# A change to a kernel

A Trainium2 kernel in raw Bass for eight cores. Each change is traced through the code before it is run; then its result is given, and at the end why.

## The inputs

From the reference program:

~~~python
kernel_name = 'mk_adaln_d1_jaxref_r8_c58ec4'
~~~

The reference program's inputs, by name, type and shape, before any split over the cores:

~~~text
L0_attn_x: float32 [8, 512, 128]
L0_attn_wq: float32 [1024, 128]
L0_attn_wk: float32 [1024, 128]
L0_attn_wv: float32 [1024, 128]
L0_attn_wo: float32 [128, 1024]
L0_ffn_g_shared: float32 [128]
L0_ffn_W1_s: float32 [2, 128, 512]
L0_ffn_b1_s: float32 [2, 512]
L0_ffn_W2_s: float32 [2, 512, 128]
L0_ffn_b2_s: float32 [2, 128]
L0_ffn_g_routed: float32 [128]
L0_ffn_W1_r: float32 [8, 128, 512]
L0_ffn_b1_r: float32 [8, 512]
L0_ffn_W2_r: float32 [8, 512, 128]
L0_ffn_b2_r: float32 [8, 128]
L0_ffn_centroids: float32 [128, 8]
L0_c: float32 [8, 128]
L0_wmod: float32 [128, 768]
~~~

## The kernel

This version passes the check below. Parts that the changes do not touch are left out, as marked.

~~~python
from contextlib import ExitStack
import concourse.bass as bass
from concourse import mybir
F32 = mybir.dt.float32
F32R = mybir.dt.float32r
ACT = mybir.ActivationFunctionType
ALU = mybir.AluOpType
AX = mybir.AxisListType
CORES = 8
P = 128
SEQ, C = 512, 128
CHUNKS, DH = 16, 64
PAIRS = CHUNKS // 2
GT = SEQ // CHUNKS
NPOS = GT * CHUNKS
GROUPS = SEQ // GT
QUADS, GQ = SEQ // P, P // GT
IT = NPOS // P
KQ = GQ * IT
TILES = QUADS * KQ
E_S, E_R, HID = 2, 8, 512
E = E_S + E_R
HT = HID // P
TOPK = 2
EPS_LN = 1e-5
EPS_RMS = float(2.0 ** -23)
EULER = 2.718281828459045
RING_S, RING_T, RING_P = 3, 2, 6
RING_H, RING_G, RING_Y, RING_W = 2, 4, 5, 2
EARLY = 7
T_LAG = 5
QK_AT, V_AT, Y_AT = ((1, 3, 8, 11), (0, 3, 8, 11), (0, 3, 8, 11)), ((6, 14),) * 3, (13, 15, 15, 15)
QK_OUT, QK_LO, V_OUT = 0, 1, 0
PV_AT = (13, 13, 13, 13, 17, 17, 17, 17)
O_AT = 18
TAIL, LAST_TAIL = 32, 77
LAST_PV, LAST_O, LAST_Y = (70, 73), 73, 75
LAST = 97
HALF_SEQ = SEQ // 2
E_HALVED = 6
HALF_TWO = (0, HALF_SEQ)
UNITS = ([(e, h, t, HALF_SEQ) for t in HALF_TWO for e in range(E_HALVED) for h in range(HT)]
         + [(e, h, 0, SEQ) for e in range(E_HALVED, E - 1) for h in range(HT)]
         + [(E - 1, h, t, HALF_SEQ) for t in HALF_TWO for h in range(HT)])
NU, NA = len(UNITS), E_HALVED * HT
MOD_AT, MOD_STEP, WARM, KEEP_WARM = 2, 2, 6, 1
SPLIT_PLAN = ((9, 33), (34, 38), (39, 43), (44, 45), (46, 48), (49, 51), (52, 53), (54, 56), (68, 73), (82, 83), (84, 88))
SPLIT_SLOTS = [k for first, last in SPLIT_PLAN for k in range(first, last)]
COPY_BEHIND = (1, 2, 5)
FIRST_V_AT, X_AT, Z_AT = (2, 4), 3, 9
GAINS_AT, CENT_AT = (5, 6, 7, 8, 9, 10, 11, 12), 19
A_AT = (66, 67, 69, 70, 70, 74, 74, 77, 78, 78, 78, 79, 79, 80, 81, 81, 82, 82, 82, 82, 85, 85, 87, 89, 90, 90, 91, 91, 94, 94,
        94, 95, 96)
ROUTE_STEP = 13
W2_LAG, END = 4, 9
GATES_AT = 31
SUMS = 1 + E_R
SUM_AT = (34, 48, 51, 52, 53, 56, 63, 65, 69, 74)
BACK_AT = 70
def end_of(n):
    e = min(n + 1, E - 1)
    return max(u for u in range(NU) if UNITS[u][0] == e and (n != SUMS - 1 or UNITS[u][2] == 0))
def sum_of(e):
    return max(0, e - E_S + 1)
def chain(eng, sem):
    seen = [0]
    def link(ins):
        seen[0] += 1
        ins.then_inc(sem, 1)
        eng.wait_ge(sem, seen[0])
    return link
def program(nc, dram):
    with ExitStack() as ctx:
        sem = lambda name: ctx.enter_context(nc.semaphore(name))
        sb = lambda name, shape, dt=F32: ctx.enter_context(nc.sbuf_tensor("t_" + name, shape, dt))
        psum = lambda name: ctx.enter_context(nc.psum_tensor(name, [P, 512], F32))
# ... lines 77 to 91 left out
        Q, KH, KL = (sb(name, [P, 2, GQ, NPOS], F32R) for name in ("Q", "KH", "KL"))
        V = sb("V", [P, 2, GQ, IT, DH])
        prob = sb("prob", [P, RING_P, NPOS])
        PT = sb("PT", [P, GQ, IT, NPOS])
        O = sb("O", [P, PAIRS, P])
# ... lines 97 to 105 left out
        gates = nc.dram_tensor("gates", (E_R, SEQ), F32, kind="Internal").ap()
        GH, GL = KH[:, 1], KL[:, 1]
        acc = PT[:, 3, 3, :]
        def part(n):
            return PT[:, n // IT, n % IT, :]
        w_late = (Q[:, 0], KH[:, 0], KL[:, 0])
        W_PARTS = ("w1H", "w1L", "w2H", "w2L")
        def weights(name, e):
            return w_early[name][:, e, :] if e < EARLY else w_late[e - EARLY][:, W_PARTS.index(name), :]
        bank_s = [psum("bank_s%d" % i) for i in range(RING_S)]
        bank_t = [psum("bank_t%d" % i) for i in range(RING_T)]
        bank_o, bank_qkv, bank_yu = psum("bank_o"), psum("bank_qkv"), psum("bank_yu")
        VW = IT * DH
        ps_y, ps_u = bank_yu[:, 0:C], bank_yu[:, C:2 * C]
        first_k, first_q = (bank_s[0], bank_s[1], bank_s[2], bank_qkv), (bank_yu, bank_o)
        first_v = (bank_t[1][:, 0:VW], bank_t[1][:, VW:2 * VW], bank_o[:, 0:VW], bank_o[:, VW:2 * VW])
        ps_mod, ps_modT, ps_z = bank_yu, bank_t[1][:, 0:2 * P], (bank_t[0], bank_t[0], bank_o, bank_o)
        bank_h, bank_y = (bank_s[0], bank_s[1]), (bank_t[0], bank_t[1], bank_o, bank_s[2], bank_qkv)
        bank_x, bank_back = bank_yu, (bank_yu, bank_t[0])
        c_loaded, small_loaded = sem("c_loaded"), sem("small_loaded")
        wmod_loaded = [sem("wmod_loaded%d" % i) for i in range(2)]
        x_loaded = [sem("x_loaded%d" % q) for q in range(QUADS)]
        wk_loaded = [sem("wk_loaded%d" % i) for i in range(2)]
        wq_loaded, hq_ready, wv_loaded, wo_loaded = sem("wq_loaded"), sem("hq_ready"), sem("wv_loaded"), sem("wo_loaded")
        expert_loaded = [sem("expert_loaded%d" % i) for i in range(RING_W)]
        const_ready, zero_ready, exp_c, silu_ready, modT_done, modT_ready, mod_done, mod_out, wo_ready = map(sem, (
            "const_ready", "zero_ready", "exp_c", "silu_ready", "modT_done", "modT_ready", "mod_done", "mod_out", "wo_ready"))
        mv_ready, rstd_ready, z_ready, zT_done, h_ready = map(sem, (
            "mv_ready", "rstd_ready", "z_ready", "zT_done", "h_ready"))
        first_k_done, qk_done, part_hi, part_lo, k_copied, v_done, first_v_ready, v_ready = map(sem, (
            "first_k_done", "qk_done", "part_hi", "part_lo", "k_copied", "v_done", "first_v_ready", "v_ready"))
        s_done, max_done, exp_done, rden_done, p_scaled, t_done, t_out, pv_done, o_dve, o_act, y_done = map(sem, (
            "s_done", "max_done", "exp_done", "rden_done", "p_scaled", "t_done", "t_out", "pv_done", "o_dve", "o_act",
            "y_done"))
        x_new, mv2_ready, rstd2_ready, u_ready, ms_ready, rr_ready, un_ready, x_out = map(sem, (
            "x_new", "mv2_ready", "rstd2_ready", "u_ready", "ms_ready", "rr_ready", "un_ready", "x_out"))
        unT_done, un_hi, un_lo, logit_done, logit_out, score_exp, cent_ready = map(sem, (
            "unT_done", "un_hi", "un_lo", "logit_done", "logit_out", "score_exp", "cent_ready"))
        w_split, h_done, g_ready, g_hi, g_lo, w2_done, y_gated, acc_done = map(sem, (
            "w_split", "h_done", "g_ready", "g_hi", "g_lo", "w2_done", "y_gated", "acc_done"))
        gate_ready, gT_done, gT_out, gate_out, back_done, res_ready, stored = map(sem, (
            "gate_ready", "gT_done", "gT_out", "gate_out", "back_done", "res_ready", "stored"))
        gates_stored, gate_loaded = sem("gates_stored"), [sem("gate_loaded%d" % i) for i in range(2)]
        dve_chain, pool_chain = sem("dve_chain"), sem("pool_chain")
        HALF = (slice(0, DH), slice(DH, P))
        def wait(eng, s, count):
            if count > 0:
                eng.wait_ge(s, count)
        def by_group(rows, bank):
            return bank[rows, :].rearrange("p (c g t) -> p c g t", c=4, g=GQ)
        def into_groups(buf, rows, par, half, odd):
            v = buf[rows, par, :, :].rearrange("p g (c o t) -> p o c g t", o=2, t=GT)
            return v[:, odd, 4 * half:4 * half + 4]
        def o_half(m, p, odd):
            slot = (2 * p + m) % GQ
            return (O[HALF[odd], :, slot * GT:(slot + 1) * GT],
                    bank_o[HALF[m], :].rearrange("p (c o t) -> p o c t", o=2, t=GT)[:, odd])
        def qk_bank(quad, f):
            return first_q[f - 2] if quad == 0 else bank_qkv
        def v_bank(quad, slot):
            return first_v[slot] if quad == 0 else bank_qkv[:, slot % 2 * VW:(slot % 2 + 1) * VW]
        def tail_quad(k, offset):
            if k == LAST_TAIL + offset:
                return QUADS - 1
            q, r = divmod(k - TAIL - offset, KQ)
            return q if r == 0 and 0 <= q < QUADS - 1 else None
        def out_pair(k):
            if k == LAST_O:
                return GROUPS // 2 - 1
            p, r = divmod(k - O_AT, 8)
            return p if r == 0 and 0 <= p < GROUPS // 2 - 1 else None
        def units_at(k):
            return [u for u, at in enumerate(A_AT) if at == k]
        def y_bank(s, t0):
            return bank_y[(s + (s == SUMS - 1 and t0 > 0)) % RING_Y]
        def g_buffer(u):
            return prob[:, (TILES + u % RING_G) % RING_P, 0:UNITS[u][3]]
        LATE_UNITS = range(len(A_AT), NU + END)
        def pe_qk(pe, quad, f):
            w, half = (wk, wq)[f // 2], f % 2
            if quad == 0:
                pe.wait_ge(wq_loaded, 16)
            else:
                if quad > 1 or f > 1:
                    pe.wait_ge(v_ready, GQ * (quad - 1) + f - f % 2)
                if f % 2:
                    pe.wait_ge(part_lo, 2 * (4 * quad + f))
            pe.wait_ge(*((h_ready, quad + 1) if f < 2 else (hq_ready, quad + 1)))
            for c in range(4):
                pair = 4 * half + c
                mm = pe.matmul(qk_bank(quad, f)[:, c * P:(c + 1) * P], w[:, pair * P:(pair + 1) * P], (hT, hTq)[f // 2][:, quad, :],
                               start=True, stop=True)
            mm.then_inc(qk_done, 1)
        def pe_first_k(pe, n):
            half, odd = divmod(n, 2)
            if odd == 0:
                pe.wait_ge(wk_loaded[half], 16)
            pe.wait_ge(h_ready, 1)
            for c in range(4):
                chunk = 2 * (4 * half + c) + odd
                for m in range(2):
                    mm = pe.matmul(first_k[n][HALF[m], c * P:(c + 1) * P], wk[:, chunk * DH:(chunk + 1) * DH],
                                   hT[:, 0, :], start=True, stop=True, tile_position=(0, m * DH))
            mm.then_inc(first_k_done, 1)
        def pe_v(pe, quad, slot):
            if quad == 0 and slot == 0:
                pe.wait_ge(wv_loaded, 16)
            if quad == 0 and slot == 2:
                pe.wait_ge(part_lo, 8)
            if quad and slot % 2 == 0:
                pe.wait_ge(part_lo, 2 * (4 * quad + slot) + 4)
            rows = wv[:].rearrange("p (a c d) -> p c a d", c=4, d=DH)
            for c in range(4):
                mm = pe.matmul(v_bank(quad, slot)[c * GT:(c + 1) * GT, :], hT[:, quad, slot * GT:(slot + 1) * GT],
                               rows[:, c], start=True, stop=True, tile_position=(0, c * GT))
            mm.then_inc(v_done, 1)
        def pe_score(pe, k):
            if k < TILES:
                quad, kq = divmod(k, KQ)
                par, slot, i = quad % 2, kq // IT, k % IT
                if k == 0:
                    pe.wait_ge(part_lo, 6)
                if k == 2:
                    pe.wait_ge(part_lo, 8)
                if quad and kq == 0:
                    pe.wait_ge(part_lo, 8 * (quad + 1))
                    pe.wait_ge(k_copied, 64 * quad)
                wait(pe, exp_done, k - RING_S + 1)
                for part in (KH, KL):
                    mm = pe.matmul(bank_s[k % RING_S][:], Q[:, par, slot, i * P:(i + 1) * P], part[:, par, slot, :],
                                   start=(part is KH), stop=(part is KL))
                mm.then_inc(s_done, 1)
        def pe_turn(pe, k):
            kt = k - T_LAG
            if 0 <= kt < TILES:
                if kt == 0:
                    pe.wait_ge(h_ready, 2)
                if kt == 1:
                    pe.wait_ge(first_v_ready, 2)
                pe.wait_ge(p_scaled, kt + 1)
                wait(pe, t_out, kt - RING_T + 1)
                for a in range(IT):
                    mm = pe.transpose(bank_t[kt % RING_T][:, a * P:(a + 1) * P],
                                      prob[:, kt % RING_P, a * P:(a + 1) * P], ident[:])
                mm.then_inc(t_done, 1)
        def pe_values(pe, k):
            quad, kq = divmod(k, KQ)
            if quad + 1 < QUADS and kq in V_AT[quad]:
                for slot in range(2):
                    pe_v(pe, quad + 1, 2 * V_AT[quad].index(kq) + slot)
        def pe_products(pe, k):
            for j, at in enumerate(PV_AT):
                p, r = divmod(k - at, 8)
                if r == 0 and 0 <= p < GROUPS // 2 - 1:
                    pe_pv(pe, p, j)
                if k == LAST_PV[j // IT]:
                    pe_pv(pe, GROUPS // 2 - 1, j)
        def pe_project(pe, k):
            quad, kq = divmod(k, KQ)
            if quad + 1 < QUADS and kq in QK_AT[quad]:
                pe_qk(pe, quad + 1, QK_AT[quad].index(kq))
        def pe_out(pe, k):
            quad, kq = k // KQ - 1, k % KQ
            last = k == LAST_Y
            if last:
                quad = QUADS - 1
            elif not (kq in Y_AT and 0 <= quad < QUADS - 1):
                return
            if last or kq == Y_AT[0]:
                pe.wait_ge(o_dve, 4 * (quad + 1))
# ... lines 276 to 284 left out
        def pe_tail(pe, k):
# ... lines 286 to 291 left out
            if quad is not None:
                if quad == 0:
                    pe.wait_ge(cent_ready, 1)
                pe.wait_ge(un_lo, quad + 1)
                cols = slice(quad * P, (quad + 1) * P)
                for n, (un, ce) in enumerate(((unH, centH), (unL, centH), (unH, centL))):
                    mm = pe.matmul(ps_u[:, 0:E_R], un[:, cols], ce[:], start=(n == 0), stop=(n == 2),
                                   skip_group_check=True)
                mm.then_inc(logit_done, 1)
        def pe_slot(pe, k):
            pe_values(pe, k)
            pe_score(pe, k)
            pe_turn(pe, k)
            pe_out(pe, k)
            pe_project(pe, k)
            pe_products(pe, k)
            pe_tail(pe, k)
            for u in units_at(k):
                pe_unit(pe, u)
        def pe_pv(pe, p, j):
            half, a = divmod(j, IT)
            cols = slice(half * NPOS // 2, (half + 1) * NPOS // 2)
            if a == 0:
                pe.wait_ge(t_out, 8 * p + IT + 2 * (half + 1))
            if j == 0:
                pe.wait_ge(*((v_ready, 2 * p + 2 - GQ) if p > 1 else (first_v_ready, GQ)))
                pe.wait_ge(h_ready, QUADS)
                wait(pe, o_dve, 2 * p)
                wait(pe, o_act, 2 * p)
            for m in range(2):
                g = 2 * p + m
                mm = pe.matmul(bank_o[HALF[m], cols], V[:, (g // GQ) % 2, g % GQ, a, :], PT[:, g % GQ, a, cols],
                               start=(a == 0), stop=(a == IT - 1), tile_position=(0, m * DH), skip_group_check=True)
            if j == 7:
                mm.then_inc(pv_done, 1)
        def pe_unit(pe, u):
# ... lines 328 to 347 left out
            if 0 <= v < NU:
                e, h, t0, n = UNITS[v]
                s = sum_of(e)
                first = h == 0 and (s or e == 0)
                closes = h == HT - 1 and (s or e == E_S - 1)
                if v == 0:
                    pe.wait_ge(t_out, TILES)
                if first and s == 2 and t0 == 0:
                    pe.wait_ge(o_act, 2 * (GROUPS // 2))
                    pe.wait_ge(o_dve, 2 * (GROUPS // 2))
                if first and t0 == 0:
                    wait(pe, y_gated, s - RING_Y + 1)
                elif first and s == SUMS - 1:
                    wait(pe, y_gated, s - RING_Y + 2)
                if h == 0:
                    pe.wait_ge(w_split, 2 * e + 2)
                pe.wait_ge(g_lo, v + 1)
                for n_pass, (w, g) in enumerate((("w2H", GH), ("w2H", GL), ("w2L", GH))):
                    mm = pe.matmul(y_bank(s, t0)[:, t0:t0 + n], weights(w, e)[:, h * P:(h + 1) * P],
                                   g[:, v % RING_G, 0:n], start=bool(first and n_pass == 0),
                                   stop=bool(closes and n_pass == 2), skip_group_check=True)
                mm.then_inc(w2_done, 1)
        def back_at(q):
            return bank_back[q // 2][:, q % 2 * P:(q % 2 + 1) * P]
        def pe_back(pe, half):
            if half == 0:
                pe.wait_ge(gT_out, 1)
                pe.wait_ge(acc_done, E_R - 2)
                pe.wait_ge(y_gated, SUMS - 1)
            for n, rows in enumerate((acc, part(SUMS - 2), part(SUMS - 1))):
                if n == 2:
                    pe.wait_ge(y_gated, SUMS + half)
                for q in range(2 * half, 2 * half + 2):
                    mm = pe.matmul(back_at(q), rows[:, q * P:(q + 1) * P], ident[:], start=(n == 0 and q % 2 == 0),
                                   stop=(n == 2), is_transpose=True, skip_group_check=True)
            mm.then_inc(back_done, 1)
        def act_qk(act, quad, f):
            for odd in range(2):
                act.wait_ge(qk_done, 4 * quad + f - 1)
                act.activation(into_groups((KH, Q)[f // 2], HALF[0], quad % 2, f % 2, odd),
                               by_group(HALF[odd], qk_bank(quad, f)), ACT.Copy).then_inc(part_hi, 1)
        def act_score(act, k):
            if k < TILES:
                act.wait_ge(max_done, k + 1)
                wait(act, t_done, k - RING_P + 1)
                r = k % RING_P
                act.activation(prob[:, r, :], bank_s[k % RING_S][:], ACT.Exp, bias=nmax[:, r:r + 1],
                               accum_out=den[:, r:r + 1]).then_inc(exp_done, 1)
        def act_project(act, k):
            quad, kq = divmod(k - QK_OUT, KQ)
            if 0 <= quad and quad + 1 < QUADS and kq in QK_AT[quad]:
                act_qk(act, quad + 1, QK_AT[quad].index(kq))
        def act_turn(act, k):
            kt = k - T_LAG
            if 0 <= kt < TILES:
                g, i = divmod(kt, IT)
                act.wait_ge(t_done, kt + 1)
                if i == 0:
                    wait(act, pv_done, g // 2 - 1)
                act.activation(PT[:, g % GQ, :, i * P:(i + 1) * P],
                               bank_t[kt % RING_T][:].rearrange("p (a q) -> p a q", a=IT), ACT.Copy).then_inc(t_out, 1)
        def act_out(act, k):
            p = out_pair(k)
            if p is not None:
                act.wait_ge(pv_done, p + 1)
                wait(act, y_done, p // 2)
                for odd in range(2):
                    o, sums = o_half(1, p, odd)
                    act.activation(o, sums, ACT.Copy).then_inc(o_act, 1)
        def act_first_k(act, n):
            act.wait_ge(first_k_done, n + 1)
            act.activation(into_groups(KH, slice(0, P), 0, *divmod(n, 2)), by_group(slice(0, P), first_k[n]), ACT.Copy
                           ).then_inc(part_hi, 1)
        def act_first_v(act, slot):
            act.wait_ge(v_done, slot - slot % 2 + 2)
            act.activation(V[:, 0, slot, :, :], v_bank(0, slot).rearrange("p (a d) -> p a d", d=DH), ACT.Copy
                           ).then_inc(first_v_ready, 1)
        def act_slot(act, k):
            act_out(act, k)
            act_turn(act, k)
            act_project(act, k)
            act_score(act, k)
            quad = tail_quad(k, 3)
            if quad is not None:
                act.wait_ge(u_ready, quad + 1)
                act.activation(sq[:], uq[:], ACT.Square, accum_out=ms[:]).then_inc(ms_ready, 1)
            quad = tail_quad(k, 7)
            if quad is not None:
                act.wait_ge(unT_done, quad + 1)
                act.activation(unH[:, quad * P:(quad + 1) * P], ps_u, ACT.Copy).then_inc(un_hi, 1)
            if k == TILES + 1:
                act.preload_act_table_set("gelu_and_others")
            for u in units_at(k):
                act_unit(act, u)
        def act_unit(act, u):
# ... lines 443 to 447 left out
                wait(act, g_lo, u - RING_G + 1)
                b = e * HT + h
                act.activation(g_buffer(u), bank_h[u % RING_H][:, 0:n], ACT.Gelu, bias=b1[:, b:b + 1]
                               ).then_inc(g_ready, 1)
            v = u - 1
            if 0 <= v < NU:
                n = UNITS[v][3]
                if v == 0:
                    act.wait_ge(s_done, TILES)
                wait(act, w2_done, v - RING_G + 1)
                act.wait_ge(g_ready, v + 1)
                act.activation(GH[:, v % RING_G, 0:n], g_buffer(v), ACT.Copy).then_inc(g_hi, 1)
            if u == GATES_AT + 1:
                act.wait_ge(gT_done, 1)
                act.activation(gT[0:E_R, :], bank_x[0:E_R, :], ACT.Copy).then_inc(gT_out, 1)
        def dve_qk(dve, quad, f, odd):
            dve.wait_ge(part_hi, 2 * (4 * quad + f) + odd + 1)
            hi, lo = ((KH, KL), (Q, Q))[f // 2]
            dve.tensor_tensor(into_groups(lo, HALF[f // 2], quad % 2, f % 2, odd), by_group(HALF[odd], qk_bank(quad, f)),
                              into_groups(hi, HALF[0], quad % 2, f % 2, odd), ALU.subtract).then_inc(part_lo, 1)
        def dve_first_k(dve, n):
            dve.wait_ge(part_hi, n + 1)
            dve.tensor_tensor(into_groups(KL, slice(0, P), 0, *divmod(n, 2)), by_group(slice(0, P), first_k[n]),
                              into_groups(KH, slice(0, P), 0, *divmod(n, 2)), ALU.subtract).then_inc(part_lo, 1)
        def dve_v(dve, quad, slot):
            dve.wait_ge(v_done, GQ * quad + slot - slot % 2 + 2)
            wait(dve, pv_done, 2 * (quad - 2) + slot // 2 + 1)
            dve.tensor_copy(V[:, quad % 2, slot, :, :], v_bank(quad, slot).rearrange("p (a d) -> p a d", d=DH)
                            ).then_inc(v_ready, 1)
        def dve_slot(dve, link, k):
            p = out_pair(k)
            if p is not None:
                dve.wait_ge(pv_done, p + 1)
                wait(dve, y_done, p // 2)
                for odd in range(2):
                    o, sums = o_half(0, p, odd)
                    dve.tensor_copy(o, sums).then_inc(o_dve, 1)
            if k < TILES:
                r = k % RING_P
                dve.wait_ge(s_done, k + 1)
                dve.tensor_reduce(nmax[:, r:r + 1], bank_s[k % RING_S][:], AX.X, ALU.max, negate=True
                                  ).then_inc(max_done, 1)
            quad, kq = divmod(k - V_OUT, KQ)
            if 0 <= quad and quad + 1 < QUADS and kq in V_AT[quad]:
                for slot in range(2):
                    dve_v(dve, quad + 1, 2 * V_AT[quad].index(kq) + slot)
            quad, kq = divmod(k - QK_LO, KQ)
            if 0 <= quad and quad + 1 < QUADS and kq in QK_AT[quad]:
                for odd in range(2):
                    dve_qk(dve, quad + 1, QK_AT[quad].index(kq), odd)
            if 1 <= k <= TILES:
                r = (k - 1) % RING_P
                dve.wait_ge(exp_done, k)
                dve.reciprocal(rden[:, r:r + 1], den[:, r:r + 1]).then_inc(rden_done, 1)
            dve_tail(dve, link, k)
            for u in units_at(k):
                dve_unit(dve, u)
        def dve_tail(dve, link, k):
# ... lines 506 to 514 left out
            if quad is not None:
                dve.wait_ge(rstd2_ready, quad + 1)
                link(dve.tensor_scalar(uq[:], xq[:], mv2[:, 0:1], rstd2[:], ALU.subtract, ALU.mult))
                link(dve.tensor_tensor(uq[:], uq[:], mod[:, 2, :], ALU.mult))
                dve.tensor_tensor(uq[:], uq[:], mod[:, 1, :], ALU.add).then_inc(u_ready, 1)
# ... lines 520 to 525 left out
            if quad is not None:
                cols = slice(quad * P, (quad + 1) * P)
                dve.wait_ge(un_hi, quad + 1)
                dve.tensor_tensor(unL[:, cols], ps_u, unH[:, cols], ALU.subtract).then_inc(un_lo, 1)
            quad = tail_quad(k, 10)
            if quad is not None:
# ... lines 532 to 559 left out
        def dve_unit(dve, u):
            v = u - 1
            if 0 <= v < NU:
                n = UNITS[v][3]
                dve.wait_ge(g_hi, v + 1)
                dve.tensor_tensor(GL[:, v % RING_G, 0:n], g_buffer(v), GH[:, v % RING_G, 0:n], ALU.subtract
                                  ).then_inc(g_lo, 1)
            if u in SUM_AT:
                n = SUM_AT.index(u)
                s, cols = min(n, SUMS - 1), slice(0, SEQ)
                if n >= SUMS - 1:
                    cols = slice((n - SUMS + 1) * HALF_SEQ, (n - SUMS + 2) * HALF_SEQ)
                dve.wait_ge(w2_done, end_of(n) + 1)
                out, y = part(s)[:, cols], y_bank(s, cols.start)[:, cols]
# ... lines 574 to 580 left out
        def dve_back(dve, half):
            quads = slice(2 * half, 2 * half + 2)
            dve.wait_ge(back_done, half + 1)
            dve.tensor_tensor(x[:, quads, :], bank_back[half][:, 0:HALF_SEQ].rearrange("p (q c) -> p q c", c=C),
                              x[:, quads, :], ALU.add).then_inc(res_ready, 1)
# ... lines 586 to 608 left out
        def split_step(pool, i):
            e, step = divmod(i, 5)
            w1, w2 = raw[:, e % RING_W, 0, :], raw[:, e % RING_W, 1, :]
            if e == EARLY and step == 0:
                pool.wait_ge(s_done, (QUADS - 1) * KQ)
            if step == 0:
# ... lines 615 to 619 left out
            if step == 2:
                pool.tensor_tensor(weights("w1L", e), w1, weights("w1H", e), ALU.subtract).then_inc(w_split, 1)
            if step == 3:
                split_link(pool.tensor_scalar(weights("w2H", e), w2, 1.0, 0.0, ALU.mult, ALU.add))
            if step == 4:
                pool.tensor_tensor(weights("w2L", e), w2, weights("w2H", e), ALU.subtract).then_inc(w_split, 1)
        pool_links = []
        def split_link(ins):
            pool_links[0](ins)
# ... lines 629 to 653 left out
        def load_expert(eng, e):
            w1, w2, i = ("w1s", "w2s", e) if e < E_S else ("w1r", "w2r", e - E_S)
            done = expert_loaded[e % RING_W]
            eng.dma_start(raw[:, e % RING_W, 0, :], dram[w1][i]).then_inc(done, 16)
            eng.dma_start(raw[:, e % RING_W, 1, :].rearrange("p (h c) -> p h c", h=HT),
                          dram[w2][i].rearrange("(h p) c -> p h c", p=P)).then_inc(done, 16)
        def copy_keys(sp, quad):
            for half in range(2):
                for buf, ready in ((KH, part_hi), (KL, part_lo)):
                    sp.wait_ge(ready, 2 * (4 * quad + half) + 2)
                    cols = slice(8 * half * GT, 8 * (half + 1) * GT)
                    sp.dma_start(buf[HALF[1], quad % 2, :, cols].bitcast(F32),
                                 buf[HALF[0], quad % 2, :, cols].bitcast(F32)).then_inc(k_copied, 16)
        block = ctx.enter_context(nc.Block())
        @block.sync
        def _(sp):
            xr = dram["x"].rearrange("(q p) c -> p q c", p=P)
            sp.dma_start(x[:, 0, :], xr[:, 0, :]).then_inc(x_loaded[0], 16)
            for i in range(2):
                cols = slice(i * 4 * P, (i + 1) * 4 * P)
                sp.dma_start(wk[:, cols], dram["wkT"][:, cols]).then_inc(wk_loaded[i], 16)
            sp.dma_start(wq[:], dram["wqT"]).then_inc(wq_loaded, 16)
# ... lines 676 to 695 left out
            for i in range(2):
                half = slice(i * QUADS // 2, (i + 1) * QUADS // 2)
                sp.wait_ge(res_ready, i + 1)
                sp.dma_start(out[:, half, :], x[:, half, :]).then_inc(stored, 16)
            sp.wait_ge(stored, 32)
        @block.tensor
        def _(pe):
# ... lines 703 to 714 left out
                pe.matmul(bank_s[0][:, 0:P], uq[:], uq[:], start=True, stop=True)
            for n in range(4):
                pe_first_k(pe, n)
            for f in range(2, 4):
                pe_qk(pe, 0, f)
            pe.wait_ge(z_ready, 2)
            pe.transpose(ps_z[1][:, P:2 * P], hT[:, 1, :], ident[:]).then_inc(zT_done, 1)
            for k in range(LAST):
                pe_slot(pe, k)
                if k == Z_AT:
                    pe.wait_ge(z_ready, QUADS)
                    pe.wait_ge(first_v_ready, GQ)
                    for q in range(2, QUADS):
                        mm = pe.transpose(ps_z[q][:, q * P:(q + 1) * P], hT[:, q, :], ident[:])
                    mm.then_inc(zT_done, 1)
                if k in FIRST_V_AT:
                    for slot in range(2):
                        pe_v(pe, 0, 2 * FIRST_V_AT.index(k) + slot)
                if k == MOD_AT:
                    pe.wait_ge(wmod_loaded[1], 16)
                    pe.matmul(ps_mod[:], scB[:], wmod[:, 2 * C:6 * C], start=True, stop=True).then_inc(mod_done, 1)
                if k == MOD_AT + MOD_STEP:
                    pe.wait_ge(mod_out, 1)
                    pe.matmul(ps_mod[:, 0:1], wmod[:, 5 * C:6 * C], scB[:, 0:1], start=True, stop=True).then_inc(mod_done, 1)
            for u in LATE_UNITS:
                if u == BACK_AT:
                    pe_back(pe, 0)
                pe_unit(pe, u)
            pe_back(pe, 1)
        @block.scalar
        def _(act):
            act.preload_act_table_set("exp_and_others")
            act.dma_start(cT[:], dram["cT"]).then_inc(c_loaded, 16)
            act.dma_start(wmod[:, 0:2 * C], dram["wmod"][:, 0:2 * C]).then_inc(wmod_loaded[0], 16)
            act.wait_ge(c_loaded, 16)
            act.activation(ec[:], cT[:], ACT.Exp, scale=-1.0).then_inc(exp_c, 1)
            act.wait_ge(modT_ready, 1)
            def modulated(q):
                act.wait_ge(zT_done, min(q, 2) + 1)
                act.activation(hT[:, q, :], ps_z[q][:, q * P:(q + 1) * P], ACT.Identity, scale=modT[:, 1:2],
                               bias=modT[:, 0:1]).then_inc(h_ready, 1)
            modulated(0)
            for n in range(4):
                act_first_k(act, n)
            for f in range(2, 4):
                act_qk(act, 0, f)
            modulated(1)
            for k in range(LAST):
                act_slot(act, k)
                if k in FIRST_V_AT:
                    for slot in range(2):
                        act_first_v(act, 2 * FIRST_V_AT.index(k) + slot)
                if k == Z_AT:
                    for q in range(2, QUADS):
                        modulated(q)
                if k == MOD_AT:
                    act.wait_ge(mod_done, 1)
                    act.activation(mod[:].rearrange("p k c -> p (k c)"), ps_mod[:], ACT.Copy).then_inc(mod_out, 1)
                if k == MOD_AT + MOD_STEP:
                    act.wait_ge(mod_done, 2)
                    act.activation(modT[:, 2:3], ps_mod[:, 0:1], ACT.Copy).then_inc(mod_out, 1)
            for u in LATE_UNITS:
                act_unit(act, u)
        @block.vector
        def _(dve):
            link = chain(dve, dve_chain)
            def statistics(q):
                dve.wait_ge(x_loaded[q], 16)
                wait(dve, mv_ready, q)
                link(dve.bn_stats(stats[:], x[:, q, :]))
                dve.bn_aggr(mv[:, q, :], stats[:]).then_inc(mv_ready, 1)
            dve.memset(uq[:], 0.0).then_inc(zero_ready, 1)
            statistics(0)
            dve.wait_ge(exp_c, 1)
            link(dve.tensor_scalar(ec[:], ec[:], 1.0, None, ALU.add))
            link(dve.reciprocal(ec[:], ec[:]))
            dve.tensor_tensor(scB[:], ec[:].to_broadcast([P, P]), cT[:].to_broadcast([P, P]), ALU.mult
                              ).then_inc(silu_ready, 1)
            dve.wait_ge(rstd_ready, 1)
            dve.tensor_scalar(hT[:, 0, :], x[:, 0, :], mv[:, 0, 0:1], rstd[:, 0:1], ALU.subtract, ALU.mult
                              ).then_inc(z_ready, 1)
            dve.wait_ge(modT_done, 1)
            dve.tensor_copy(modT[:, 0:1], ps_modT[:, 0:1])
            dve.tensor_scalar(modT[:, 1:2], ps_modT[:, P:P + 1], 1.0, None, ALU.add).then_inc(modT_ready, 1)
            dve_first_k(dve, 0)
            dve_first_k(dve, 1)
            statistics(1)
            dve_first_k(dve, 2)
            dve_first_k(dve, 3)
            for f in range(2, 4):
                for odd in range(2):
                    dve_qk(dve, 0, f, odd)
            for k in range(LAST):
                dve_slot(dve, link, k)
                if k == X_AT:
                    for q in range(2, QUADS):
                        statistics(q)
                if k == CENT_AT:
                    dve.wait_ge(small_loaded, 64)
                    link(dve.tensor_copy(centH[:], cent[:]))
                    dve.tensor_tensor(centL[:], cent[:], centH[:], ALU.subtract).then_inc(cent_ready, 1)
                    dve.tensor_tensor(b2s[:], b2T[:, 0:1], b2T[:, 1:2], ALU.add)
            for u in LATE_UNITS:
                if u == BACK_AT:
                    dve_back(dve, 0)
                dve_unit(dve, u)
            dve_back(dve, 1)
        @block.gpsimd
        def _(pool):
            link = chain(pool, pool_chain)
            pool_links.append(link)
            link(pool.memset(ident[:], 0.0))
            pool.affine_select(out=ident[:], in_=ident[:], compare_op=ALU.not_equal, fill=1.0, base=0,
                               pattern=[[-1, P]], channel_multiplier=1).then_inc(const_ready, 1)
            link(pool.memset(minus_half[:], -0.5))
            def scaled(q):
                pool.wait_ge(h_ready, q + 1)
                pool.tensor_scalar(hTq[:, q, :], hT[:, q, :], float(DH) ** -0.5, 1.0, ALU.mult, ALU.mult
                                   ).then_inc(hq_ready, 1)
            def deviation(q):
                pool.wait_ge(mv_ready, q + 1)
                link(pool.tensor_scalar(rstd[:, q:q + 1], mv[:, q, 1:2], EPS_LN, 1.0, ALU.add, ALU.mult))
                return pool.tensor_tensor(rstd[:, q:q + 1], rstd[:, q:q + 1], minus_half[:], ALU.pow)
            def normalized(q):
                link(deviation(q))
                pool.tensor_scalar(hT[:, q, :], x[:, q, :], mv[:, q, 0:1], rstd[:, q:q + 1], ALU.subtract, ALU.mult
                                   ).then_inc(z_ready, 1)
            deviation(0).then_inc(rstd_ready, 1)
# ... lines 843 to 849 left out
            for k in range(LAST):
                pool_slot(pool, k)
                if k in GAINS_AT:
                    pool_gains(pool, link, GAINS_AT.index(k))
                if k == X_AT:
                    for q in range(2, QUADS):
                        normalized(q)
                if k == Z_AT + 1:
                    for q in range(2, QUADS):
                        scaled(q)
# ... lines 860 to 867 left out
def kernel(L0_attn_x, L0_attn_wq, L0_attn_wk, L0_attn_wv, L0_attn_wo, L0_ffn_g_shared, L0_ffn_W1_s, L0_ffn_b1_s,
# ... lines 869 to 883 left out
    shared = {k + "_dram": np.ascontiguousarray(v) for k, v in shared.items()}
    rows, cond = a(L0_attn_x), a(L0_c)
    maps = [dict(shared, x_dram=np.ascontiguousarray(rows[b]), cT_dram=np.ascontiguousarray(cond[b:b + 1].T))
            for b in range(CORES)]
    nc = bacc.Bacc("TRN2", target_bir_lowering=False, num_devices=1)
    dram = {k[:-5]: nc.dram_tensor(k, v.shape, F32, kind="ExternalInput").ap() for k, v in maps[0].items()}
    dram["out"] = nc.dram_tensor("out_dram", (SEQ, C), F32, kind="ExternalOutput").ap()
    program(nc, dram)
    r = run_bass_kernel_spmd(nc, maps, core_ids=list(range(CORES)))
    return np.stack([r.results[b]["out_dram"] for b in range(CORES)])
~~~

## The check

Each version is built for the chip and then run in the instruction-level simulator with its race detector on. The run must end, and the outputs must be finite and agree with the reference within bounds. A version can fail by a data race, a semaphore race, a deadlock, NaN or inf, wrong values, a read of memory that it has not written, or a refusal by the build. The simulator fills memory that was never written with NaN and refuses most reads of bytes that still belong to an earlier tile.

## Change 1, to the kernel above

~~~diff
--- before.py
+++ after.py
@@ -47,7 +47,7 @@
 SPLIT_PLAN = ((9, 33), (34, 38), (39, 43), (44, 45), (46, 48), (49, 51), (52, 53), (54, 56), (68, 73), (82, 83), (84, 88))
 SPLIT_SLOTS = [k for first, last in SPLIT_PLAN for k in range(first, last)]
 COPY_BEHIND = (1, 2, 5)
-FIRST_V_AT, X_AT, Z_AT = (2, 4), 3, 9
+FIRST_V_AT, REST_AT, X_AT, Z_AT = (2, 4), 0, 3, 9
 GAINS_AT, CENT_AT = (5, 6, 7, 8, 9, 10, 11, 12), 19
 A_AT = (66, 67, 69, 70, 70, 74, 74, 77, 78, 78, 78, 79, 79, 80, 81, 81, 82, 82, 82, 82, 85, 85, 87, 89, 90, 90, 91, 91, 94, 94,
         94, 95, 96)
@@ -132,8 +132,8 @@
             "const_ready", "zero_ready", "exp_c", "silu_ready", "modT_done", "modT_ready", "mod_done", "mod_out", "wo_ready"))
         mv_ready, rstd_ready, z_ready, zT_done, h_ready = map(sem, (
             "mv_ready", "rstd_ready", "z_ready", "zT_done", "h_ready"))
-        first_k_done, qk_done, part_hi, part_lo, k_copied, v_done, first_v_ready, v_ready = map(sem, (
-            "first_k_done", "qk_done", "part_hi", "part_lo", "k_copied", "v_done", "first_v_ready", "v_ready"))
+        first_k_done, first_hi, first_lo, qk_done, part_hi, part_lo, k_copied, v_done, first_v_ready, v_ready = map(sem, (
+            "first_k_done", "first_hi", "first_lo", "qk_done", "part_hi", "part_lo", "k_copied", "v_done", "first_v_ready", "v_ready"))
         s_done, max_done, exp_done, rden_done, p_scaled, t_done, t_out, pv_done, o_dve, o_act, y_done = map(sem, (
             "s_done", "max_done", "exp_done", "rden_done", "p_scaled", "t_done", "t_out", "pv_done", "o_dve", "o_act",
             "y_done"))
@@ -148,6 +148,7 @@
         gates_stored, gate_loaded = sem("gates_stored"), [sem("gate_loaded%d" % i) for i in range(2)]
         dve_chain, pool_chain = sem("dve_chain"), sem("pool_chain")
         HALF = (slice(0, DH), slice(DH, P))
+        ALL, FIRST, REST = slice(0, GQ), slice(0, 1), slice(1, GQ)
         def wait(eng, s, count):
             if count > 0:
                 eng.wait_ge(s, count)
@@ -186,6 +187,8 @@
             if quad == 0:
                 pe.wait_ge(wq_loaded, 16)
             else:
+                if quad == 1 and f == 0:
+                    pe.wait_ge(part_lo, 4)
                 if quad > 1 or f > 1:
                     pe.wait_ge(v_ready, GQ * (quad - 1) + f - f % 2)
                 if f % 2:
@@ -224,8 +227,11 @@
                 quad, kq = divmod(k, KQ)
                 par, slot, i = quad % 2, kq // IT, k % IT
                 if k == 0:
-                    pe.wait_ge(part_lo, 6)
+                    pe.wait_ge(part_lo, 3)
+                    pe.wait_ge(first_lo, 3)
                 if k == 2:
+                    pe.wait_ge(first_lo, 5)
+                if k == IT:
                     pe.wait_ge(part_lo, 8)
                 if quad and kq == 0:
                     pe.wait_ge(part_lo, 8 * (quad + 1))
@@ -414,10 +420,19 @@
                 for odd in range(2):
                     o, sums = o_half(1, p, odd)
                     act.activation(o, sums, ACT.Copy).then_inc(o_act, 1)
-        def act_first_k(act, n):
+        def first_key(buf, n, share):
+            return into_groups(buf, slice(0, P), 0, *divmod(n, 2))[:, :, share, :]
+        def first_query(rows, f, odd, share):
+            return into_groups(Q, rows, 0, f % 2, odd)[:, :, share, :]
+        def act_first_k(act, n, share, done):
             act.wait_ge(first_k_done, n + 1)
-            act.activation(into_groups(KH, slice(0, P), 0, *divmod(n, 2)), by_group(slice(0, P), first_k[n]), ACT.Copy
-                           ).then_inc(part_hi, 1)
+            act.activation(first_key(KH, n, share), by_group(slice(0, P), first_k[n])[:, :, share, :], ACT.Copy
+                           ).then_inc(done, 1)
+        def act_first_q(act, f, share, done):
+            act.wait_ge(qk_done, f - 1)
+            for odd in range(2):
+                act.activation(first_query(HALF[0], f, odd, share), by_group(HALF[odd], first_q[f - 2])[:, :, share, :],
+                               ACT.Copy).then_inc(done, 1)
         def act_first_v(act, slot):
             act.wait_ge(v_done, slot - slot % 2 + 2)
             act.activation(V[:, 0, slot, :, :], v_bank(0, slot).rearrange("p (a d) -> p a d", d=DH), ACT.Copy
@@ -465,10 +480,14 @@
             hi, lo = ((KH, KL), (Q, Q))[f // 2]
             dve.tensor_tensor(into_groups(lo, HALF[f // 2], quad % 2, f % 2, odd), by_group(HALF[odd], qk_bank(quad, f)),
                               into_groups(hi, HALF[0], quad % 2, f % 2, odd), ALU.subtract).then_inc(part_lo, 1)
-        def dve_first_k(dve, n):
-            dve.wait_ge(part_hi, n + 1)
-            dve.tensor_tensor(into_groups(KL, slice(0, P), 0, *divmod(n, 2)), by_group(slice(0, P), first_k[n]),
-                              into_groups(KH, slice(0, P), 0, *divmod(n, 2)), ALU.subtract).then_inc(part_lo, 1)
+        def dve_first_k(dve, n, share, ready, count, done):
+            dve.wait_ge(ready, count)
+            dve.tensor_tensor(first_key(KL, n, share), by_group(slice(0, P), first_k[n])[:, :, share, :],
+                              first_key(KH, n, share), ALU.subtract).then_inc(done, 1)
+        def dve_first_q(dve, f, odd, share, ready, count, done):
+            dve.wait_ge(ready, count)
+            dve.tensor_tensor(first_query(HALF[1], f, odd, share), by_group(HALF[odd], first_q[f - 2])[:, :, share, :],
+                              first_query(HALF[0], f, odd, share), ALU.subtract).then_inc(done, 1)
         def dve_v(dve, quad, slot):
             dve.wait_ge(v_done, GQ * quad + slot - slot % 2 + 2)
             wait(dve, pv_done, 2 * (quad - 2) + slot // 2 + 1)
@@ -732,6 +751,7 @@
                         pe_v(pe, 0, 2 * FIRST_V_AT.index(k) + slot)
                 if k == MOD_AT:
                     pe.wait_ge(wmod_loaded[1], 16)
+                    pe.wait_ge(part_lo, 6)
                     pe.matmul(ps_mod[:], scB[:], wmod[:, 2 * C:6 * C], start=True, stop=True).then_inc(mod_done, 1)
                 if k == MOD_AT + MOD_STEP:
                     pe.wait_ge(mod_out, 1)
@@ -754,10 +774,14 @@
                 act.activation(hT[:, q, :], ps_z[q][:, q * P:(q + 1) * P], ACT.Identity, scale=modT[:, 1:2],
                                bias=modT[:, 0:1]).then_inc(h_ready, 1)
             modulated(0)
-            for n in range(4):
-                act_first_k(act, n)
+            for n in range(3):
+                act_first_k(act, n, ALL, part_hi)
+            act_first_k(act, 3, FIRST, first_hi)
             for f in range(2, 4):
-                act_qk(act, 0, f)
+                act_first_q(act, f, FIRST, first_hi)
+            act_first_k(act, 3, REST, part_hi)
+            act_first_q(act, 2, REST, part_hi)
+            act_first_q(act, 3, REST, part_hi)
             modulated(1)
             for k in range(LAST):
                 act_slot(act, k)
@@ -796,16 +820,22 @@
             dve.wait_ge(modT_done, 1)
             dve.tensor_copy(modT[:, 0:1], ps_modT[:, 0:1])
             dve.tensor_scalar(modT[:, 1:2], ps_modT[:, P:P + 1], 1.0, None, ALU.add).then_inc(modT_ready, 1)
-            dve_first_k(dve, 0)
-            dve_first_k(dve, 1)
+            for n in range(3):
+                dve_first_k(dve, n, ALL, part_hi, n + 1, part_lo)
+            dve_first_k(dve, 3, FIRST, first_hi, 1, first_lo)
+            for odd in range(2):
+                dve_first_q(dve, 2, odd, FIRST, first_hi, 2 + odd, first_lo)
             statistics(1)
-            dve_first_k(dve, 2)
-            dve_first_k(dve, 3)
-            for f in range(2, 4):
-                for odd in range(2):
-                    dve_qk(dve, 0, f, odd)
+            for odd in range(2):
+                dve_first_q(dve, 3, odd, FIRST, first_hi, 4 + odd, first_lo)
             for k in range(LAST):
                 dve_slot(dve, link, k)
+                if k == REST_AT:
+                    dve_first_k(dve, 3, REST, part_hi, 4, part_lo)
+                if k in (REST_AT, REST_AT + 1):
+                    for odd in range(2):
+                        f = 2 + k - REST_AT
+                        dve_first_q(dve, f, odd, REST, part_hi, 5 + 2 * (f - 2) + odd, part_lo)
                 if k == X_AT:
                     for q in range(2, QUADS):
                         statistics(q)
~~~

### Trace

1. The diff, in order.
 - Constants: `REST_AT = 0` is new.
 - Semaphores: `first_hi`, `first_lo` are new.
 - Slices: `ALL`, `FIRST`, `REST` over the four group slots (0:4, 0:1, 1:4).
 - `pe_qk`: quad 1, f 0 gains a wait `part_lo` 4 (bank_qkv).
 - `pe_score`: k=0 waits `part_lo` 3 and `first_lo` 3; k=2 waits `first_lo` 5; k=4 waits `part_lo` 8.
 - ACT helpers: `first_key`, `first_query`, `act_first_k` with a share, `act_first_q` (KH, Q, bank_s0..2, bank_qkv, bank_yu, bank_o).
 - DVE helpers: `dve_first_k`, `dve_first_q` likewise (KL, Q upper half).
 - Tensor block: the `MOD_AT` matmul waits `part_lo` 6 (bank_yu).
 - Scalar and vector blocks: the copies are split into FIRST and REST. DVE's REST work moves behind slots 0 and 1, and `statistics(1)` moves later.

2. Shapes. GT=32, GQ=4, NPOS=512, IT=4, KQ=16. `into_groups` returns [p, c=4, g=4, t=32], so `[:, :, share, :]` selects the slot dimension. FIRST gives [p,4,1,32] and REST [p,4,3,32]. `by_group` gives "p c g t" with c=4, g=4 and takes the same index. Both operands agree, with the partition in dim 0 and at most three further dims. Each DVE subtract has one PSUM input and one SBUF input, so the one-PSUM-input limit holds. The outputs are SBUF float32r tensors, as in `act_qk`. `ALL` reproduces the whole pattern. The operands are legal.

3. Coverage. For key n=3, `divmod(3,2)` is (1,1): odd chunks 9..15, slot 0 by FIRST and slots 1..3 by REST. For queries, `first_query(rows, f, odd, share)` uses half f%2. f=2 covers columns 0..255 and f=3 covers 256..511, in both odd values. The source `HALF[odd]` of `first_q[f - 2]` equals the old `qk_bank(0, f)`. Every element that was written before is still written once, high part in the lower half and remainder in the upper half of Q.

4. Counts on ACT. `part_hi`: keys 0,1,2 give 3, key 3 REST gives 4, f=2 REST gives 5,6, f=3 REST gives 7,8. `first_hi`: key 3 is 1, f=2 gives 2,3, f=3 gives 4,5. DVE waits: keys 0..2 on n+1; key 3 FIRST on 1; f=2 FIRST on 2+odd; f=3 FIRST on 4+odd; key 3 REST on `part_hi` 4; REST queries on `5 + 2 * (f - 2) + odd`, which is 5,6 and 7,8. All match the producing instruction. Only ACT raises these two.

5. Counts on DVE. `part_lo` is 3 before the loop. Slot 0 brings 4, then 5,6; slot 1 brings 7,8. `QK_LO` is 1 and `QK_AT[0]` starts at 1, so `dve_qk(1,0)` runs at k=2, wanting `part_hi` 9 and 10 and raising `part_lo` to 9,10. Later constants such as `8 * (quad + 1)` therefore keep their meaning. `first_lo` is 1, then 2,3, then 4,5, and DVE alone raises it. No count can be met by another increment.

6. Does score k=0 read anything unfinished? It reads Q slot 0 columns 0..127 and all 512 columns of KH and KL slot 0. Keys 0..2 are complete at `part_lo` 3, key 3's slot 0 at `first_lo` 1, and f=2's slot 0 at 2,3. k=1 reads columns 128..255, also f=2. k=2 and 3 read 256..511, which is f=3, complete at `first_lo` 5. k=4 opens slot 1 and waits `part_lo` 8. ACT's writes are covered because DVE waited on each before incrementing. Closed by `if k == IT: pe.wait_ge(part_lo, 8)`.

7. Do REST writes overlap PE reads at k=0..3? REST writes start at element 512 of the parity row, and k<4 reads elements 0..511. Quad 1's copies go to parity 1. The regions are disjoint.

8. Are the PSUM sources overwritten while REST still needs them?
 - bank_s0..2: scores k=0,1,2 overwrite them; keys 0..2 were read by DVE at `part_lo` 3, which k=0 waits for.
 - bank_qkv: the next writer is `pe_qk(1, 0)` at k=1. The new wait on 4 follows DVE's key 3 REST read, which itself follows ACT's.
 - bank_yu: the next writer is the modulation matmul at k=2. The new wait on 6 covers both f=2 REST reads.
 - bank_o: the next writer is `pe_v(0, 2)` at k=4, after `pe.wait_ge(part_lo, 8)`, both in `pe_score` at k=4 and in `pe_v`. This covers f=3 REST. `ps_z[2]` in bank_o comes at k=9.
 At k=2 `pe_v` slots 0,1 go to bank_t[1], which REST never touches. Every overwrite is ordered.

9. Deadlock, first trips. PE before the loop needs `z_ready` 2, so `mv_ready` 2 from `statistics(1)`. DVE reaches that after `first_hi` 3, which needs keys 0..3 and query f=2 from PE; those are issued earlier on PE. ACT's `modulated(1)` needs `zT_done` 2, raised by PE before its loop, and all ACT REST copies precede it. DVE slot 0 waits `s_done` 1, for which PE needs only `first_lo` 3. REST then finds `part_hi` up to 6 without any later dependency. At k=1 PE issues the score before `pe_project`, whose wait of 4 needs only `s_done` 1 on DVE. DVE slot 1 needs `s_done` 2 and `exp_done` 1; ACT slot 0 gives the latter after `max_done` 1. Then 7,8 follow. PE at k=2 waits `first_lo` 5, met before DVE's loop, and 6 for the modulation. At k=3 `pe_qk(1,1)` waits 10, from DVE slot 2, which waits `s_done` 3 from PE's k=2 score. At k=4 the wait for 8 is already behind 10. No cycle.

10. Moved `statistics(1)`: it reads x and writes `stats` and `mv[:,1]`. Its `mv_ready` 1 wait still orders the reuse of `stats`. Pool's left-out lines around `normalized(1)` cannot be seen, but the increments of `mv_ready` keep their order.

11. Can ACT and DVE now read one bank at once? ACT issues key 3 REST (bank_qkv, all partitions) after its FIRST copies with no wait on DVE. DVE's key 3 FIRST read of that bank waits only for `first_hi` 1. The same holds for f=2 in bank_yu and f=3 in bank_o, on equal halves. Nothing orders these read pairs. The Trainium skill's "PSUM — Partial Sum Buffer" says that even two reads by different engines on one bank × quadrant collide. In the replaced code each bank's ACT copy ended before DVE read the same quadrants, so this exposure is new.

12. Does it occur in time? By the skill's cycle table, ACT's 512-element copy from PSUM is about 570 ns and DVE's about 660 ns. From the first ACT key: ACT ends key 2 near 1710 and key 3 FIRST near 1960, the four FIRST queries near 2960, key 3 REST near 3420. DVE ends key 2 near 2550 and reads key 3 FIRST until about 2810, before ACT returns to bank_qkv. f=2 FIRST takes DVE to about 3310; ACT returns to bank_yu near 3420. f=3 FIRST follows `statistics(1)`, roughly 3900..4400, and ACT reaches bank_o near 4340, on the lower half while DVE is on the upper. The pairs come close but mostly miss. They read unchanged bytes, so as a memory race by bytes there is no writer. Whether the detector counts unordered reads of one bank is not settled by the code.

13. Weighing. Counts, coverage, overwrites and progress all close. The riskiest new access is DVE's deferred read of bank_qkv in slot 0, closed by `pe.wait_ge(part_lo, 4)`. The remaining doubt is the unordered ACT/DVE read pair of step 11, a hardware hazard that would surface as a bank conflict if read pairs are policed. The forecast is a pass, with B as the alternative.

Verdict before the run: it passes the check (chance of passing: 70 in 100).

### Result

The version failed with a data race.

~~~text
PsumBankConflict: PSUM bank conflict (core 0): Activation READ(bank_qkv) and the earlier DVE READ(bank_qkv) both use PSUM bank 6, partitions 0-31, and nothing orders them: the earlier instruction is DVE instruction #13 and engine Activation is only synchronized with DVE instructions through #9.
Prior Instruction I-2706 : DVE TensorTensor wait:S[first_hi]>=1 out=[dt.float32r@t_KL_set+288:[[4096, 128], [64, 4], [1, 32]]] in=[dt.float32@bank_qkv_set:[[512, 128], [128, 4], [1, 32]], dt.float32r@t_KH_set+288:[[4096, 128], [64, 4], [1, 32]]] op=AluOpType.subtract  update:S[first_lo]++1
Current Instruction I-1828 : ACT Activation wait:S[first_k_done]>=4 out=[dt.float32r@t_KH_set+800:[[4096, 128], [64, 4], [512, 3], [1, 32]]] in=[dt.float32@bank_qkv_set+32:[[512, 128], [128, 4], [1, 96]], 0, 1, 0] func=ActivationFunctionType.Copy  update:S[part_hi]++1
~~~

## Trying a fix

Step 11 found this fault. Activation's `act_first_k(act, 3, REST, part_hi)` and DVE #13, key 3 FIRST, both read bank_qkv, PSUM bank 6; ACT knows DVE only through #9. REST needs `first_lo` 1; the query RESTs in bank_yu and bank_o likewise need 3 and 5.

~~~diff
--- before.py
+++ after.py
@@ -780,6 +780,9 @@
             for f in range(2, 4):
                 act_first_q(act, f, FIRST, first_hi)
+            act.wait_ge(first_lo, 1)
             act_first_k(act, 3, REST, part_hi)
+            act.wait_ge(first_lo, 3)
             act_first_q(act, 2, REST, part_hi)
+            act.wait_ge(first_lo, 5)
             act_first_q(act, 3, REST, part_hi)
             modulated(1)
~~~

Each wait puts ACT's REST read behind DVE's last FIRST read of the same bank; DVE's REST reads already follow through `part_hi`. The new risk is a cycle: `first_lo` 5 lies behind `statistics(1)`, but that needs `x_loaded[1]` and `mv_ready` 1, and `modulated(1)` already depended on it through `z_ready` 2. All five `first_hi` increments precede the waits. A hidden conflict in left-out lines remains possible but unlikely. Chance of passing: 90 in 100.

The patched version passed the check.

The run confirms that the three waits on `first_lo` together clear the check; none was tested alone, and the patched version was not run on a chip. The patch cures the fault and keeps the split. It gives up ACT's freedom to start REST copies ahead of DVE's FIRST reads, and waits 3 and 5 also hold each query's first copy for a read in other quadrants. That `z_ready` 2 depends on `statistics(1)` rests on left-out lines.

## Why change 1 failed

The deciding rule, stated by the message and by the Trainium skill's PSUM page: two engines may not be in one bank × quadrant unordered, reads included. Before the change ACT copied the data of each of these banks' quadrants once, ahead of DVE's subtract there, and did not come back to those quadrants before PE refilled them. Overlapping reads on a chip give `PSUM_COLLISION`, status 1004 and mostly wrong read data; whether these overlap there was not run.

The trace in hindsight. Step 11 had the cause: "Nothing orders these read pairs." The error is in steps 12 and 13. Step 12 let estimated durations count as separation, and called the detector's treatment of read pairs unsettled by the code. The stated check does not name bank conflicts, but step 11 had already cited the rule for reads, so a missing semaphore path was enough reason to expect a failure. Step 12's remark that there is no writer is true but beside the bank rule.

Its timing was also loose. It put ACT on the lower half of `bank_o` with DVE on the upper from single-instruction estimates, while nothing in the failing version holds ACT there.

Step 8 closes only overwrites by PE. Step 13's "riskiest new access", the deferred DVE read, is indeed ordered; the riskier one was ACT's REST read. The patched version leaves the deferred read as it was and orders ACT's return.

The counts in steps 4 and 5 stand.

To carry over. When one PSUM copy is split so that an engine comes back to the same bank × quadrant after signalling another engine's read of it, look for a semaphore path from that read to the return, even where both only read and the columns differ. Estimated timing does not replace that path.
